# A change to a kernel

A Trainium2 kernel in raw Bass. Each change is traced through the code before it is run; then its result is given, and at the end why.

## The inputs

The reference program's inputs, by name, type and shape:

~~~text
x: float32 [2, 1024, 256]
cond_256: float32 [2, 64]
L0_cond_q_right: float32 [4, 64]
L0_cond_spectral_gate: float32 [1, 1, 1, 64]
L1_cond_Wq: float32 [256, 256]
L1_cond_Wk: float32 [256, 256]
L1_cond_Wv: float32 [256, 256]
L1_cond_Wo: float32 [256, 256]
L1_cond_g1w: float32 [256, 64]
L1_cond_g1b: float32 [256]
L1_cond_b1w: float32 [256, 64]
L1_cond_b1b: float32 [256]
L1_cond_g2w: float32 [256, 64]
L1_cond_g2b: float32 [256]
L1_cond_b2w: float32 [256, 64]
L1_cond_b2b: float32 [256]
L1_cond_gate_w: float32 [1024, 256]
L1_cond_hid_w: float32 [1024, 256]
L1_cond_out_w: float32 [256, 1024]
~~~

## The kernel

This version passes the check below. Parts that the changes do not touch are left out, as marked.

~~~python
import concourse.bass as bass
from concourse import mybir
from contextlib import ExitStack
P = 128
BATCH, SEQ, D = 2, 1024, 256
HEADS, DH = 16, 16
HIDDEN = 1024
QUAT = D // 4
DT = 64
TOK = BATCH * SEQ
NT = TOK // P
CT = 4
CW = CT * P
NCH = NT // CT
BCH = NCH // BATCH
KT = D // P
GH = 4
NG = BATCH * HEADS // GH
LT = SEQ // P
HALF = 512
NHALF = SEQ // HALF
QT = HALF // P
VW = DH + 1
Q_PARTS = (0, 0, 1)
K_PARTS = (0, 1, 0)
PROD_ROWS = DH * len(K_PARTS)
ALL_ROWS = PROD_ROWS + 2
ROWS = 64
PAIRS = GH // 2
# ... lines 30 to 36 stand in the diff
DIRECT = 2
COEFS = 39
QEPS, NEPS = 1e-8, 1e-6
def build(nc, xt, cond, coef, wt, gwt, ft, out):
# ... lines 41 to 43 left out
    with ctx:
        def sb(name, shape, dt, scope=None):
            return (scope or ctx).enter_context(nc.sbuf_tensor(name, shape, dt))
        def sem(name):
            return ctx.enter_context(nc.semaphore(name))
        ident = sb("ident", [P, P], f32)
        x1 = sb("x1", [P, NT, D], f32)
        attn = sb("attn", [P, NT, D], f32)
        wo_hi, wo_lo = (sb(f"wo_{s}", [P, KT, D], f32r) for s in ("hi", "lo"))
        gb = sb("gb", [P, BATCH, 8], f32)
        sumsq = sb("sumsq", [P, 2, NT], f32)
        ms = sb("ms", [P, 2, NT], f32)
        inv_rms = sb("inv_rms", [P, 2, NT], f32)
        neg_half = sb("neg_half", [P, CT], f32)
        squares = sb("squares", [P, 2, D], bf16)
# ... lines 59 to 61 left out
        o_raw = sb("o_raw", [P, CT, GH, VW], f32)
# ... lines 63 to 88 left out
        prob = [sb(f"prob{i}", [P, HALF], f32, scope_b) for i in range(PR)]
        ot = sb("ot", [P, HALF], f32, scope_b)
# ... lines 91 to 95 left out
        at_hi = sb("at_hi", [P, KT, CW], f32r, scope_b)
        at_lo = sb("at_lo", [P, KT, CW], f32r, scope_b)
        xs2 = sb("xs2", [P, CT, D], f32, scope_b)
        yn_f = sb("yn_f", [P, KT, CW], f32, scope_b)
        yn_hi = [sb(f"yn_hi{i}", [P, KT, CW], f32r, scope_b) for i in range(BCH)]
        yn_lo = [sb(f"yn_lo{i}", [P, KT, CW], f32r, scope_b) for i in range(BCH)]
# ... lines 102 to 108 left out
        psum = ctx.enter_context(nc.psum_tensor("psum", [P, 8, 512], f32))
        scr_qk = nc.dram_tensor("scr_qk", (2, 2, D, TOK), f32, kind="Internal").ap()
        scr_max = nc.dram_tensor("scr_max", (NG * NHALF, 2, GH * QT, P), f32, kind="Internal").ap()
        plan, bank_total = {}, [0] * 8
        before = {}
# ... lines 114 to 119 left out
        NSTEP = NG * NHALF * LT
        UNITS = NG * GH * LT
        GU = GH * LT
        HU = GH * QT
        T_AT = 2
        def unit(u):
            half, pair, t, e = u % GU // HU, u % HU // (2 * QT), u % (2 * QT) // 2, u % 2
            return u // GU, e, pair, half * QT + t
# ... lines 128 to 144 stand in the diff
        def side_items(step):
# ... lines 146 to 153 stand in the diff
            return items
        last_output = ("O", NG * NHALF - 1)
        max_no = {}
        for item in [("max", u) for u in range(HU + LEAD)] + [i for step in range(NSTEP) for i in max_items(step)]:
# ... lines 158 to 166 stand in the diff
        early = [("W", 0), ("L0", 0), ("SC", 0), ("L0", 1), ("xs_T", 0), ("SC", 1), ("L0", 2),
                 ("QK", 0, 0), ("QK", 0, 1), ("xs_T", 1), ("W", 1), ("SC", 2)]
        early += [("SEL", w, pair, 0) for pair in range(PAIRS) for w in (1, 0)]
        early += [("QK", 1, 0), ("QK", 1, 1), ("V", 0, 0), ("V", 0, 1)]
        early += [("SEL", w, pair, 1) for pair in range(PAIRS) for w in (1, 0)]
        tail = [("L0", 3), ("SC", 3), ("QK", 0, 2), ("QK", 0, 3), ("xs_T", 2), ("V", 1, 0), ("V", 1, 1),
# ... lines 173 to 183 stand in the diff
        def direct(c, j):
            return c < BCH and j < DIRECT
        qk_tiles = [step[1:] for step in prep if step[0] == "QK"]
        qk_no = {tile: i for i, tile in enumerate(qk_tiles)}
        rest_no = {tile: i for i, tile in enumerate(tile for tile in qk_tiles if not direct(*tile))}
# ... lines 189 to 195 left out
        for step in prep:
# ... lines 197 to 218 left out
        for step in fin:
# ... lines 220 to 247 left out
        ms_ready = sem("ms_ready")
        inv_ready = sem("inv_ready")
# ... lines 250 to 259 left out
        max_filled = [sem(f"max_filled{e}") for e in range(2)]
        max_used = sem("max_used")
        ones_loaded = sem("ones_loaded")
        o_cleared = sem("o_cleared")
# ... lines 264 to 269 stand in the diff
        nmax_hi_ready = sem("nmax_hi_ready")
# ... lines 271 to 284 stand in the diff
        h_hi_ready = sem("h_hi_ready")
        h_lo_ready = sem("h_lo_ready")
        h_used = sem("h_used")
        stored = sem("stored")
        def wait_filled(eng, *key):
            eng.wait_ge(tile_filled, plan[key][0] + 1)
        def wait_evacuated(eng, *key):
            eng.wait_ge(evacuated[plan[key][1]], plan[key][2])
        def wait_bank(eng, *key):
            if before[key]:
                eng.wait_ge(evacuated[plan[key][1]], before[key])
        def bank_of(*key):
            return psum[:, plan[key][1], :]
        def free_sem(*key):
            return evacuated[plan[key][1]]
        def max_slot(item):
# ... lines 301 to 307 stand in the diff
            return gb[:, b, i:i + 1]
        def wait_h_used(eng, n):
            c, ht = ffn_units[n]
            if ht == HT - 1:
                wait_filled(eng, "out", c, CT - 1)
            else:
                eng.wait_ge(h_used, c * (HT - 1) + ht + 1)
        def wait_item(eng, *item):
            eng.wait_ge(max_used, max_no[item] + 1)
# ... lines 317 to 324 stand in the diff
            r, i = n // 2, n % 2
            if r < 4:
# ... lines 327 to 337 stand in the diff
        def wait_preparation(eng):
            wait_filled(eng, *last_use[NCH - 1][1])
            eng.wait_ge(parts_ready, len(rest_no))
            for j in range(4):
                wait_saved(eng, j, NCH - 1)
                wait_saved(eng, j, NCH - 2)
        block = ctx.enter_context(nc.Block())
        @block.sync
        def _(sp):
# ... lines 347 to 370 left out
            def load_stack(g):
                b, hg = g // (NG // BATCH), g % (NG // BATCH)
                if g >= SLOTS:
                    sp.wait_ge(pv_done, (g - SLOTS + 1) * NHALF * LT)
                for j in (hg // 2 * 2, hg // 2 * 2 + 1):
                    for c in range(BCH):
                        wait_saved(sp, j, b * BCH + c)
                ch, tok = slice(hg * GH * DH, (hg + 1) * GH * DH), slice(b * SEQ, (b + 1) * SEQ)
                for w, (stack, parts) in enumerate(((q_st, Q_PARTS), (k_st, K_PARTS))):
                    for i, part in enumerate(parts):
                        src = scr_qk[w, part, ch, tok].rearrange("(p e d) t -> e d p t", e=2, d=DH)
                        for e in range(2):
                            row = ROWS * e + DH * i
                            sp.dma_start(stack[g % SLOTS][row:row + DH, :, :].bitcast(f32), src[e]
                                         ).then_inc(stack_loaded[g % SLOTS], 16)
            def load_max(n):
# ... lines 387 to 390 left out
                src = scr_max[n].rearrange("a (e p t) l -> e a p (t l)", e=2, p=PAIRS)
# ... lines 392 to 395 left out
            for step in prep:
                what, rest = step[0], step[1:]
                if what == "L0" and rest[0] + 2 < NCH:
                    wait_filled(sp, "L0", rest[0], 1)
                    load_x(rest[0] + 2)
                elif what == "QK":
                    save_parts(*rest)
                    if rest == (1, 1):
                        load_stack(1)
                elif step == ("item", ("pair", 0, 1)):
# ... lines 406 to 412 stand in the diff
                load_max(NHALF * g - 1)
                load_max(NHALF * g)
            load_max(NHALF * NG - 1)
            def store(c, first, last):
                for tt in range(first, last):
                    wait_evacuated(sp, "out", c, tt)
                rows = slice((c % BCH) * CW + first * P, (c % BCH) * CW + last * P)
                sp.dma_start(out[c // BCH, rows, :].rearrange("(t p) d -> p t d", p=P),
                             attn[:, c * CT + first:c * CT + last, :]).then_inc(stored, 16)
# ... lines 422 to 425 left out
            sp.wait_ge(stored, 16 * (NCH - 1 + CT))
        @block.gpsimd
        def _(pool):
# ... lines 429 to 438 left out
            nc.gpsimd.memset(v_sb[:, :, :, DH:VW], 1.0).then_inc(consts_ready, 1)
            def low_weights(i):
                pool.wait_ge(w_hi_ready, i + 1)
                hi, lo = (w_hi[:, i, :, :], w_lo[:, i, :, :]) if i < 3 else (wo_hi[:, :, :], wo_lo[:, :, :])
                nc.gpsimd.tensor_tensor(lo, w_raw[:, i, :, :], hi.bitcast(f32), ALU.subtract).then_inc(w_lo_ready, 1)
            def low_part(c):
                for kt in range(KT):
                    pool.wait_ge(xn_hi_ready, KT * c + kt + 1)
                    nc.gpsimd.tensor_tensor(xn_lo[c % 2][:, kt, :], xf[:, kt, :],
                                            xn_hi[c % 2][:, kt, :].bitcast(f32), ALU.subtract
                                            ).then_inc(xn_lo_ready, 1)
            def inverse_root(norm, c):
                pool.wait_ge(ms_ready, NCH * norm + c + 1)
                t = slice(c * CT, (c + 1) * CT)
                nc.gpsimd.tensor_tensor(inv_rms[:, norm, t], ms[:, norm, t], neg_half[:, :], ALU.pow
                                        ).then_inc(inv_ready, 1)
            def add_residuals(c):
# ... lines 456 to 462 stand in the diff
                wait_e_used(pool, "T", n)
                if n:
                    pool.wait_ge(nmax_saved, 16 * n)
                nc.gpsimd.tensor_copy(nmax_t[:, 0, :], nmax_raw[:, :]).then_inc(nmax_hi_ready, 1)
                pool.wait_ge(nmax_hi_ready, n + 1)
                nc.gpsimd.tensor_tensor(nmax_t[:, 1, :], nmax_raw[:, :], nmax_t[:, 0, :].bitcast(f32),
                                        ALU.subtract).then_inc(nmax_split, 1)
# ... lines 470 to 486 left out
            def normalise(n):
# ... lines 488 to 494 left out
                ).then_inc(o_normed, 1)
            wait_preparation(pool)
            for step in range(NSTEP):
                if step in fw_steps:
# ... lines 499 to 502 left out
                    nc.gpsimd.tensor_tensor(fw_dst(n, 1), f_raw[:, n % 2, :], fw_dst(n, 0).bitcast(f32), ALU.subtract
                                            ).then_inc(fw_ready, 1)
                for item in side_items(step):
                    if item[0] == "O":
# ... lines 507 to 541 stand in the diff
                elif step[0] == "SC":
                    inverse_root(1, step[1])
                elif step[0] == "WO" and step[2] == 1:
                    c = step[1]
                    for pair in range(2):
                        wait_evacuated(pool, "WO", c, pair)
                    add_residuals(c)
                elif step[0] == "y_T":
                    low_part2(step[1], step[2])
                elif step[0] == "F" and 1 <= step[1] <= len(ffn_units):
                    n = step[1] - 1
                    pool.wait_ge(h_hi_ready, n + 1)
                    nc.gpsimd.tensor_tensor(h_lo[n % 3][:, :], h_f[n % 2][:, :], h_hi[n % 3][:, :].bitcast(f32),
                                            ALU.subtract).then_inc(h_lo_ready, 1)
        @block.scalar
        def _(act):
# ... lines 558 to 560 left out
            def sum_squares(norm, t, src):
                n = norm * NT + t
                if n >= 2:
                    act.wait_ge(squares_done, n - 1)
                nc.scalar.activation(squares[:, n % 2, :], src, ACT.Square, accum_out=sumsq[:, norm, t:t + 1]
                                     ).then_inc(squares_done, 1)
            def square_tokens(c):
                for pair in range(2):
                    wait_filled(act, "L0", c, pair)
                    for i in range(2):
                        sum_squares(0, c * CT + 2 * pair + i, bank_of("L0", c, pair)[:, i * D:(i + 1) * D])
            def norm_affine(norm, c, kt):
# ... lines 573 to 582 stand in the diff
                nc.scalar.activation((yn_f if norm else xf)[:, kt, :], bank_of(*key), ACT.Identity,
                                     scale=gb_col(b, norm, 0, kt), bias=gb_col(b, norm, 1, kt)
                                     ).then_inc(free_sem(*key), 1)
            def part1(c, j):
                n = rest_no.get((c, j))
                wait_filled(act, "QK", c, j)
                if c >= (2 if j < DIRECT else 1):
                    wait_saved(act, j, c - (2 if j < DIRECT else 1))
                scale = 1.0 if j % 2 else DH ** -0.5
                nc.scalar.activation(qk_parts[part_buffer(c, j)][:, 0, :], bank_of("QK", c, j), ACT.Copy, scale=scale
                                     ).then_inc(part1_ready, 1)
                if n is not None:
                    if n >= 3:
                        act.wait_ge(parts_ready, n - 2)
                    nc.scalar.activation(qk_rest[n % 3][:, :], bank_of("QK", c, j), ACT.Copy, scale=scale
                                         ).then_inc(free_sem("QK", c, j), 1)
            def copy_maxima(n, src):
                if n:
                    act.wait_ge(nmax_split, n)
                return nc.scalar.activation(nmax_raw[:, :], src[0:HU, 0:P], ACT.Copy)
            for step in prep:
# ... lines 604 to 616 left out
                elif what == "SC" and rest[0] >= DVE_CHUNKS:
# ... lines 618 to 622 left out
                    for i in range(CT):
                        n = c * CT + i
                        last = nc.scalar.activation(xs[c % 2][:, i, :], x1[:, n, :], ACT.Copy,
                                                    scale=inv_rms[:, 0, n:n + 1])
# ... lines 627 to 647 left out
                                         ACT.Copy).then_inc(free_sem("V", c, pair), 1)
                elif step == ("item", ("T", 0)):
                    wait_filled(act, "T", 0)
                    copy_maxima(0, bank_of("T", 0)).then_inc(free_sem("T", 0), 1)
            def copy_outputs(n, src):
                if n:
                    act.wait_ge(o_normed, n)
                o = src.rearrange("p (t h d) -> p t h d", t=CT, h=GH)
                return nc.scalar.activation(o_raw[:, :, :, :], o[:, :, :, 0:VW], ACT.Copy)
            def copy_o_bank(o, part):
                cols = slice(part * (HALF // 2), (part + 1) * (HALF // 2))
                if part:
                    act.wait_ge(pv_done, LT * (o + 1))
                else:
                    act.wait_ge(o_half_done, o + 1)
                    if o:
                        act.wait_ge(side_filled, side_no["O", o - 1] + 1)
                nc.scalar.activation(ot[:, cols], O_BANK[:, cols], ACT.Copy).then_inc(o_copied, 1)
# ... lines 666 to 715 stand in the diff
                        act.wait_ge(fw_ready, 2 * r)
                    act.dma_start(f_raw[:, :, :].rearrange("p a n -> p (a n)"), ft[:, r, :]).then_inc(f_loaded, 16)
            def high_hidden(n):
                wait_evacuated(act, "hid", n)
                if n >= 3:
                    wait_h_used(act, n - 3)
                nc.scalar.activation(h_hi[n % 3][:, :], h_f[n % 2][:, :], ACT.Copy).then_inc(h_hi_ready, 1)
            for step in fin:
                what, rest = step[0], step[1:]
                if what == "O":
                    wait_filled(act, *step)
                    copy_outputs(rest[0], bank_of(*step)).then_inc(free_sem(*step), 1)
                elif what == "a_T":
                    c, kt = rest
                    wait_filled(act, "a_T", c, kt)
                    nc.scalar.activation(at_hi[:, kt, :], bank_of("a_T", c, kt), ACT.Copy).then_inc(at_hi_ready, 1)
# ... lines 732 to 749 left out
        def _(dve):
# ... lines 751 to 781 left out
            for k, (a, b, op) in enumerate(((1, 2, ALU.add), (3, 2, ALU.subtract), (1, 3, ALU.subtract),
                                            (2, 1, ALU.subtract))):
                last = nc.vector.tensor_tensor(tmp[:, :, k:k + 1], r(a), r(b), op)
# ... lines 785 to 800 left out
            for b in range(BATCH):
# ... lines 802 to 804 left out
                last = nc.vector.tensor_tensor(gb[:, b, :], gb[:, b, :], qc[:, 7:15], ALU.add)
            last.then_inc(gb_ready, 1)
            def mean_squares(norm, c):
                t = slice(c * CT, (c + 1) * CT)
                nc.vector.tensor_scalar(ms[:, norm, t], sumsq[:, norm, t], 1.0 / D, NEPS, ALU.mult, ALU.add
                                        ).then_inc(ms_ready, 1)
            def scale_tokens(norm, c, src, dst, ready):
                dve.wait_ge(inv_ready, NCH * norm + c + 1)
                for i in range(CT):
                    n = c * CT + i
                    last = nc.vector.tensor_scalar(dst[:, i, :], src[:, n, :], inv_rms[:, norm, n:n + 1], None,
                                                   ALU.mult)
                last.then_inc(ready, 1)
            def copy_tokens(c):
                for pair in range(2):
                    t = c * CT + 2 * pair
                    dve.wait_ge(squares_done, t + 2)
                    nc.vector.tensor_copy(x1[:, t:t + 2, :], bank_of("L0", c, pair).rearrange("p (t d) -> p t d", t=2)
                                          ).then_inc(free_sem("L0", c, pair), 1)
            def item_of_max_slot(item):
                what, n = item[0], item[1]
                slot = max_slot(item)
                dve.wait_ge(max_filled[unit(item[1])[1]], item[1] // 2 + 1)
                if what == "max":
                    b, (_, e, pair, t) = n // HU % 2, unit(n)
# ... lines 830 to 835 stand in the diff
                    dve.wait_ge(o_normed, n)
                nc.vector.reciprocal(rsum[:, :, :, :], o_raw[:, :, :, DH:VW]).then_inc(rsum_ready, 1)
            for step in prep:
                what, rest = step[0], step[1:]
                if what == "L0" and rest[0] < NCH - 1:
                    copy_tokens(rest[0])
                elif what == "SC":
# ... lines 843 to 845 left out
                    dve.wait_ge(squares_done, CT * (c + 1))
                    mean_squares(0, c)
                    if c < DVE_CHUNKS:
                        for pair in range(2):
                            wait_evacuated(dve, "L0", c, pair)
# ... lines 851 to 862 left out
                elif what == "QK" and direct(*rest):
# ... lines 864 to 866 left out
                    nc.vector.scalar_tensor_tensor(out=parts[:, 1, :], in0=bank_of("QK", c, j),
                                                   scalar=1.0 if j % 2 else DH ** -0.5,
                                                   in1=parts[:, 0, :].bitcast(f32), op0=ALU.mult, op1=ALU.subtract
                                                   ).then_inc(free_sem("QK", c, j), 1)
                elif what == "SEL" and rest[0] == 1:
                    _, pair, c = rest
                    wait_filled(dve, *step)
                    nc.vector.tensor_scalar(k_st[0][:, pair, c * CW:(c + 1) * CW], bank_of(*step), ones_col[:, 0:1], None,
                                            ALU.add).then_inc(free_sem(*step), 1)
# ... lines 876 to 880 left out
            nc.vector.memset(O_BANK, 0.0).then_inc(o_cleared, 1)
            for s in range(NSTEP):
                for i, item in enumerate(max_items(s)):
# ... lines 884 to 891 stand in the diff
                    reciprocal_sums(rest[0])
# ... lines 893 to 899 stand in the diff
                if what == "WO":
                    c, pair = rest
                    t = c * CT + 2 * pair
                    wait_filled(dve, "WO", c, pair)
                    nc.vector.tensor_tensor(attn[:, t:t + 2, :], bank_of("WO", c, pair).rearrange("p (t d) -> p t d", t=2),
                                            x1[:, t:t + 2, :], ALU.add).then_inc(free_sem("WO", c, pair), 1)
                    continue
                if what == "SC":
                    c = rest[0]
                    dve.wait_ge(squares_done, NT + CT * (c + 1))
# ... lines 910 to 912 left out
                if what == "y_T":
                    c, kt = rest
                    wait_evacuated(dve, "y_T", c, kt)
# ... lines 916 to 933 left out
        def _(pe):
# ... lines 935 to 952 left out
            def split_product(dst, stationary, moving, first=True, last=True):
                passes = [(s, m) for (sh, sl), (mh, ml) in zip(stationary, moving)
                          for s, m in ((sl, mh), (sh, ml), (sh, mh))]
                for i, (s, m) in enumerate(passes):
                    ins = nc.tensor.matmul(dst, s, m, start=first and i == 0, stop=last and i == len(passes) - 1)
# ... lines 958 to 981 left out
            def do_pair(*units):
                items = [("max", u) for u in units]
# ... lines 984 to 1003 left out
            def transpose_maxima(n, dst):
                wait_item(pe, "max", HU * n + HU - 1)
                return nc.tensor.transpose(dst[0:HU, 0:P], nmax[:, n % 2, :, :, :].rearrange("p e a t -> p (e a t)"),
                                           ident[:, :])
            def transpose_outputs(n, dst):
                pe.wait_ge(o_copied, 2 * (n + 1))
                return blocks(dst, [ot[:, t * P:(t + 1) * P] for t in range(CT)])
# ... lines 1011 to 1019 stand in the diff
                elif what == "O":
                    last = transpose_outputs(n, dst)
# ... lines 1022 to 1028 stand in the diff
                    last = blocks(dst, y_blocks(item[2]))
                last.then_inc(side_filled, 1)
            def scores(s, i):
                g, half, kt = s // (NHALF * LT), s // LT % NHALF, s % LT
# ... lines 1033 to 1051 stand in the diff
                        pe.wait_ge(o_cleared, 1)
                if kt == LT - 1 and part == 1:
                    pe.wait_ge(o_copied, 2 * (s // LT) + 1)
# ... lines 1055 to 1063 stand in the diff
            for step in prep:
                what, rest = step[0], step[1:]
                if what == "L0":
                    c = rest[0]
# ... lines 1068 to 1070 left out
                    for pair in range(2):
                        wait_bank(pe, "L0", c, pair)
# ... lines 1073 to 1075 left out
                                last = nc.tensor.matmul(bank_of("L0", c, pair)[:, i * D:(i + 1) * D],
                                                        x_t[c % 2][:, kt, t * P:(t + 1) * P], rot[:, kt, :],
                                                        start=kt == 0, stop=kt == KT - 1)
# ... lines 1079 to 1084 left out
                elif what == "QK":
# ... lines 1086 to 1090 left out
                    cols = slice((j // 2) * P, (j // 2 + 1) * P)
# ... lines 1092 to 1115 left out
                elif step == ("item", ("T", 0)):
                    wait_bank(pe, "T", 0)
                    transpose_maxima(0, bank_of("T", 0)).then_inc(tile_filled, 1)
# ... lines 1119 to 1123 left out
            pe.wait_ge(w_lo_ready, 4)
            for s in range(NSTEP + 1):
                items = max_items(s) if s < NSTEP else []
                pair = len(items) >= 2 and items[0][0] == items[-1][0] == "max"
# ... lines 1128 to 1133 stand in the diff
                    if pair:
                        max_around(items[0], s, (2, 3))
                    else:
                        for i in (2, 3):
                            scores(s, i)
                for item in side_items(s) if s < NSTEP else []:
                    do_side(item)
                if s >= 1:
                    values(s - 1, 1)
                if s + 1 < NSTEP:
                    if pair:
                        max_around(items[-1], s + 1, (0, 1))
# ... lines 1146 to 1152 stand in the diff
                    transposes(("a_T", *rest), attn_blocks(*rest))
                    continue
                if what == "WO":
                    c, pair = rest
                    for kt in range(KT):
                        wait_evacuated(pe, "a_T", c, kt)
                    wait_bank(pe, "WO", c, pair)
                    project_out(bank_of("WO", c, pair), pair).then_inc(tile_filled, 1)
                    continue
                if what == "y_T":
                    c, kt = rest
                    pe.wait_ge(ys_ready, c + 1)
# ... lines 1165 to 1169 left out
                if what != "F":
                    continue
                n = rest[0]
                if n == OUT_LAG:
                    pe.wait_ge(max_used, len(max_no))
# ... lines 1175 to 1184 stand in the diff
                        split_product(bank_of(name, n),
                                      [(fw_hi[:, w, kt, cols], fw_lo[:, w, kt, cols]) for kt in range(KT)],
                                      [(yn_hi[c][:, kt, :], yn_lo[c][:, kt, :]) for kt in range(KT)]
                                      ).then_inc(tile_filled, 1)
                if n >= OUT_LAG:
                    m = n - OUT_LAG
                    c, ht = ffn_units[m]
                    pe.wait_ge(h_lo_ready, m + 1)
                    for tt in range(CT):
# ... lines 1194 to 1196 left out
                        ins = split_product(bank_of("out", c, tt)[:, 0:D], [(h_hi[m % 3][:, t], h_lo[m % 3][:, t])],
                                            [(fo_hi[:, ht, :], fo_lo[:, ht, :])], ht == 0, ht == HT - 1)
                        if ht == HT - 1:
                            ins.then_inc(tile_filled, 1)
                    if ht < HT - 1:
                        ins.then_inc(h_used, 1)
def layouts(x, q_right, gate, wq, wk, wv, wo, norm_w, norm_b, cond, gate_w, hid_w, out_w):
    import numpy as _np
    def turned(w):
        rows, cols = w.shape
# ... lines 1207 to 1224 left out
def kernel(**inputs):
# ... lines 1226 to 1237 left out
    for name, value in laid.items():
        arrays[f"in_{name}"] = _np.ascontiguousarray(value)
        args.append(nc.dram_tensor(f"in_{name}", value.shape, _mybir.dt.from_np(value.dtype), kind="ExternalInput").ap())
    args.append(nc.dram_tensor("out_x", (BATCH, SEQ, D), _mybir.dt.float32, kind="ExternalOutput").ap())
# ... lines 1242 to 1244 left out
~~~

## The check

Each version is built for the chip and then run in the instruction-level simulator with its race detector on. The run must end, and the outputs must be finite and agree with the reference within bounds. A version can fail by a data race, a semaphore race, a deadlock, NaN or inf, wrong values, a read of memory that it has not written, or a refusal by the build. The simulator fills memory that was never written with NaN and refuses most reads of bytes that still belong to an earlier tile.

## Change 1, to the kernel above

~~~diff
--- before.py
+++ after.py
@@ -30,7 +30,7 @@
 SLOTS = 3
 EB = 3
 PR = 8
-LEAD = 12
+LEAD = 10
 HT = HIDDEN // P
 DVE_CHUNKS = 3
 DVE_NORMS = 2
@@ -128,17 +128,14 @@
         def head_rows(e, n):
             return slice(ROWS * e, ROWS * e + n)
         HEAD_ORDER = ((0, 0), (0, 1), (1, 0), (1, 1))
-        half_done = NSTEP // BATCH
-        placed = {half_done + d: item for d, item in (
-            (-4, ("a_T", 0, 0)), (-3, ("a_T", 0, 1)), (-1, ("WO", 0, 0)), (2, ("WO", 0, 1)),
-            (5, ("a_T", 1, 0)), (7, ("a_T", 1, 1)), (10, ("WO", 1, 0)), (13, ("WO", 1, 1)),
-            (15, ("y_T", 0, 0)), (18, ("y_T", 0, 1)), (23, ("y_T", 1, 0)), (26, ("y_T", 1, 1)))}
+        WIDE = (UNITS - HU - LEAD) // 2 + 2
+        EW = EB + 4
+        placed = {WIDE: [("a_T", 0, 0), ("a_T", 0, 1)], WIDE + 1: [("WO", 0, 0)], WIDE + 2: [("WO", 0, 1)],
+                  WIDE + 3: [("a_T", 1, 0), ("a_T", 1, 1)], WIDE + 4: [("WO", 1, 0)],
+                  WIDE + 5: [("WO", 1, 1), ("y_T", 0, 0)], WIDE + 6: [("y_T", 0, 1)],
+                  WIDE + 8: [("y_T", 1, 0)], WIDE + 9: [("y_T", 1, 1)]}
         fw_loads = {8 * r + 4: r for r in range(6)}
         fw_steps = {8 * r + 7 + i: 2 * r + i for r in range(6) for i in range(2)}
-        square_steps = {half_done + 1: (0, 0), half_done + 4: (0, 1), half_done + 12: (1, 0), half_done + 15: (1, 1)}
-        mean_steps = {half_done + 6: 0, half_done + 17: 1}
-        cuts = [placed[step] for step in sorted(placed) if placed[step][0] != "WO"]
-        cut_no = {item: i for i, item in enumerate(cuts)}
         def max_items(step):
             first = HU + LEAD + 2 * step
             return [("max", first), ("max", first + 1)] if first < UNITS else []
@@ -146,8 +143,7 @@
             items = []
             if step % LT == 1 and step > LT:
                 items.append(("O", step // LT - 1))
-            if step in placed:
-                items.append(placed[step])
+            items += placed.get(step, [])
             first = HU + LEAD + 2 * step
             if first % HU == T_AT and first // HU - 1 < NG * NHALF:
                 items.append(("T", first // HU - 1))
@@ -158,9 +154,11 @@
             max_no[item] = len(max_no)
         e_no = {("S", 0, 0): 0, ("S", 0, 1): 1}
         for step in range(NSTEP):
-            for item in ([("S", step, 2), ("S", step, 3)] + side_items(step)
-                         + [("S", step + 1, i) for i in range(2) if step + 1 < NSTEP]):
+            for item in ([("S", step, i) for i in (2, 3) if step <= WIDE] + side_items(step)
+                         + [("S", step + 1, i) for i in range(2 if step < WIDE else GH) if step + 1 < NSTEP]):
                 e_no[item] = len(e_no)
+        wide_no = e_no["S", WIDE, 2]
+        by_vector = [n for item, n in e_no.items() if n >= wide_no and item[0] != "S"]
         side_no = {}
         for item in [i for step in range(NSTEP) for i in side_items(step)]:
             side_no[item] = len(side_no)
@@ -173,11 +171,12 @@
                 ("QK", 1, 2), ("QK", 1, 3), ("xs_T", 3)] + qkv(2) + qkv(3)
         pending = [("pair", u, u + 1) for u in range(0, HU + LEAD, 2)]
         pending.insert((HU + T_AT) // 2, ("T", 0))
-        alone = [("SC", 3), ("QK", 1, 2), ("xs_T", 2), ("xs_T", 3)]
+        paired = {("L0", 3), ("QK", 0, 2), ("QK", 0, 3), ("V", 1, 0), ("QK", 1, 2), ("xs_T", 3)}
+        paired |= {(w, c, j) for c in range(2, NCH) for w, j in (("QK", 1), ("QK", 3), ("V", 1))}
         prep = early + [("switch",), ("item", pending.pop(0))]
         for what in tail:
             prep.append(what)
-            if pending and what not in alone:
+            if what in paired:
                 prep.append(("item", pending.pop(0)))
                 if prep[-1][1][0] == "T":
                     prep.append(("item", pending.pop(0)))
@@ -264,6 +263,7 @@
         scores_filled = [sem(f"scores_filled{e}") for e in range(2)]
         side_filled = sem("side_filled")
         e_used = sem("e_used")
+        v_used = sem("v_used")
         pv_done = sem("pv_done")
         o_copied = sem("o_copied")
         o_half_done = sem("o_half_done")
@@ -271,14 +271,11 @@
         nmax_split = sem("nmax_split")
         rsum_ready = sem("rsum_ready")
         o_normed = sem("o_normed")
-        wo_added = sem("wo_added")
         at_hi_ready = sem("at_hi_ready")
         squares_done = sem("squares_done")
         x12_ready = sem("x12_ready")
         ys_ready = sem("ys_ready")
         yn_hi_ready = sem("yn_hi_ready")
-        cut_hi_ready = sem("cut_hi_ready")
-        cut_ready = sem("cut_ready")
         fw_hi_ready = sem("fw_hi_ready")
         fw_ready = sem("fw_ready")
         yn_lo_ready = sem("yn_lo_ready")
@@ -301,7 +298,11 @@
             s = 2 * (max_no[item] % 2)
             return psum[:, s:s + 2, :]
         def e_bank(*item):
-            return psum[:, 4 + e_no[item] % EB, :]
+            n = e_no[item]
+            if n < wide_no:
+                return psum[:, 4 + n % EB, :]
+            k = (n - wide_no) % EW
+            return psum[:, k if k < 4 else 4 + (wide_no + k - 4) % EB, :]
         O_BANK = psum[:, 7, :]
         def gb_col(b, norm, off, kt):
             i = 4 * norm + 2 * off + kt
@@ -317,8 +318,12 @@
         def wait_e_used(eng, *item):
             if item in (("T", 0), last_output):
                 wait_evacuated(eng, *item)
+            elif e_no[item] in by_vector:
+                eng.wait_ge(v_used, by_vector.index(e_no[item]) + 1)
             else:
-                eng.wait_ge(e_used, e_no[item] + 1)
+                eng.wait_ge(e_used, scalar_tiles(e_no[item] + 1))
+        def scalar_tiles(n):
+            return n - sum(v < n for v in by_vector)
         def last_o_of(c):
             return NHALF * (NG // BATCH * (c // BCH + 1) - 1) + c % BCH
         def fw_dst(n, part):
@@ -327,11 +332,6 @@
                 return (fw_hi, fw_lo)[part][:, r // 2, r % 2, i * 512:i * 512 + 512]
             ht = 4 * (r - 4) + 2 * i
             return (fo_hi, fo_lo)[part][:, ht:ht + 2, :].rearrange("p a d -> p (a d)")
-        def wait_cut(eng, *item):
-            eng.wait_ge(cut_ready, cut_no[item] + 1)
-        def cut_dst(item, part):
-            hi_lo = (at_hi, at_lo) if item[0] == "a_T" else (yn_hi[item[1]], yn_lo[item[1]])
-            return hi_lo[part][:, item[2], :]
         def wait_saved(eng, j, c):
             count = c // 2 + 1 if j < DIRECT else c + 1
             eng.wait_ge(parts_saved[part_buffer(c, j)], 16 * count)
@@ -406,7 +406,7 @@
                     copy_ones()
                 elif step == ("item", ("T", 0)):
                     load_max(0)
-                    load_stack(2)
+            load_stack(2)
             for g in range(1, NG):
                 if SLOTS <= g + 1 < NG:
                     load_stack(g + 1)
@@ -456,7 +456,7 @@
                 t = slice(c * CT, (c + 1) * CT)
                 nc.gpsimd.tensor_tensor(x1[:, t, :], x1[:, t, :], attn[:, t, :], ALU.add).then_inc(x12_ready, 1)
             def low_part2(c, kt):
-                pool.wait_ge(yn_hi_ready, KT * (c - BCH) + kt + 1)
+                pool.wait_ge(yn_hi_ready, KT * c + kt + 1)
                 nc.gpsimd.tensor_tensor(yn_lo[c][:, kt, :], yn_f[:, kt, :], yn_hi[c][:, kt, :].bitcast(f32),
                                         ALU.subtract).then_inc(yn_lo_ready, 1)
             def split_maxima(n):
@@ -507,35 +507,12 @@
                         normalise(item[1])
                     elif item[0] == "T":
                         split_maxima(item[1])
-                    elif item[0] == "WO":
+                    elif item[0] == "WO" and item[2] == 1:
                         wait_e_used(pool, *item)
-                        t = item[1] * CT + 2 * item[2]
-                        nc.gpsimd.tensor_tensor(attn[:, t:t + 2, :], attn[:, t:t + 2, :], x1[:, t:t + 2, :], ALU.add
-                                                ).then_inc(wo_added, 1)
-                if step in mean_steps:
-                    c = mean_steps[step]
-                    pool.wait_ge(squares_done, NT + CT * (c + 1))
-                    nc.gpsimd.tensor_scalar(ms[:, 1, c * CT:(c + 1) * CT], sumsq[:, 1, c * CT:(c + 1) * CT],
-                                            1.0 / D, NEPS, ALU.mult, ALU.add).then_inc(ms_ready, 1)
-                    inverse_root(1, c)
-                    pool.wait_ge(inv_ready, NCH + c + 1)
-                    t = slice(c * CT, (c + 1) * CT)
-                    if c:
-                        wait_e_used(pool, "y_T", c - 1, 1)
-                    nc.gpsimd.tensor_tensor(xs2[:, :, :], attn[:, t, :],
-                                            inv_rms[:, 1, t].unsqueeze(2).to_broadcast([P, CT, D]), ALU.mult
-                                            ).then_inc(ys_ready, 1)
-                    pool.wait_ge(ys_ready, c + 1)
-                    add_residuals(c)
-                    pool.wait_ge(x12_ready, c + 1)
-                item = placed.get(step)
-                if item in cut_no:
-                    n = cut_no[item]
-                    wait_e_used(pool, *item)
-                    nc.gpsimd.tensor_copy(cut_dst(item, 0), yn_f[:, n % 2, :]).then_inc(cut_hi_ready, 1)
-                    pool.wait_ge(cut_hi_ready, n + 1)
-                    nc.gpsimd.tensor_tensor(cut_dst(item, 1), yn_f[:, n % 2, :], cut_dst(item, 0).bitcast(f32),
-                                            ALU.subtract).then_inc(cut_ready, 1)
+                        inverse_root(1, item[1])
+                        add_residuals(item[1])
+                    elif item[0] == "y_T":
+                        low_part2(item[1], item[2])
             for step in fin:
                 if step == last_output:
                     normalise(step[1])
@@ -573,10 +550,8 @@
                 b = c // BCH
                 key = ("y_T" if norm else "xs_T", c, kt)
                 act.wait_ge(gb_ready, 1)
-                if norm and c == BCH:
-                    act.wait_ge(cut_ready, len(cuts))
-                elif norm:
-                    act.wait_ge(yn_lo_ready, KT * (c - BCH - 1) + kt + 1)
+                if norm:
+                    act.wait_ge(yn_lo_ready, KT * (c - 1) + kt + 1)
                 elif c:
                     act.wait_ge(xn_lo_ready, KT * (c - 1) + kt + 1)
                 wait_filled(act, *key)
@@ -666,50 +641,24 @@
             def side_item(item):
                 act.wait_ge(side_filled, side_no[item] + 1)
                 src = e_bank(*item)
-                if item[0] == "T":
-                    ins = copy_maxima(item[1], src)
-                elif item[0] == "O":
-                    ins = copy_outputs(item[1], src)
-                elif item[0] == "WO":
-                    t = item[1] * CT + 2 * item[2]
-                    ins = nc.scalar.activation(attn[:, t:t + 2, :], src.rearrange("p (t d) -> p t d", t=2), ACT.Copy)
-                else:
-                    i = cut_no[item]
-                    if i == 0:
-                        wait_preparation(act)
-                    if i >= 2:
-                        wait_cut(act, *cuts[i - 2])
-                    if item[0] == "y_T":
-                        ins = nc.scalar.activation(yn_f[:, i % 2, :], src, ACT.Identity,
-                                                   scale=gb_col(item[1] // BCH, 1, 0, item[2]),
-                                                   bias=gb_col(item[1] // BCH, 1, 1, item[2]))
-                    else:
-                        ins = nc.scalar.activation(yn_f[:, i % 2, :], src, ACT.Copy)
+                ins = copy_maxima(item[1], src) if item[0] == "T" else copy_outputs(item[1], src)
                 ins.then_inc(e_used, 1)
             wait_filled(act, *last_use[NCH - 1][1])
             act.wait_ge(w_lo_ready, 4)
             for s in range(NSTEP + 1):
-                if s == NSTEP:
-                    copy_o_bank(s // LT - 1, 0)
-                else:
-                    for h in range(GH):
-                        if s and s % LT == 0 and h == PAIRS:
-                            copy_o_bank(s // LT - 1, 0)
-                        e, pair = HEAD_ORDER[h]
-                        act.wait_ge(scores_filled[e], PAIRS * s + pair + 1)
-                        if s >= PR // GH and h == 0:
-                            act.wait_ge(pv_done, s - PR // GH + 1)
-                        nc.scalar.activation(prob[(GH * s + h) % PR][:, :], e_bank("S", s, h), ACT.Exp
-                                             ).then_inc(e_used, 1)
-                if s and s % LT == 0:
+                for h in range(GH if s < NSTEP else 0):
+                    if s and s % LT == 0 and h == PAIRS and s < WIDE:
+                        copy_o_bank(s // LT - 1, 0)
+                    e, pair = HEAD_ORDER[h]
+                    act.wait_ge(scores_filled[e], PAIRS * s + pair + 1)
+                    if s >= PR // GH and h == 0:
+                        act.wait_ge(pv_done, s - PR // GH + 1)
+                    nc.scalar.activation(prob[(GH * s + h) % PR][:, :], e_bank("S", s, h), ACT.Exp
+                                         ).then_inc(e_used, 1)
+                if s and s % LT == 0 and s < WIDE:
                     copy_o_bank(s // LT - 1, 1)
-                for item in side_items(s) if s < NSTEP else []:
+                for item in side_items(s) if s < WIDE else []:
                     side_item(item)
-                if s in square_steps:
-                    c, pair = square_steps[s]
-                    act.wait_ge(wo_added, 2 * c + pair + 1)
-                    for i in range(2):
-                        sum_squares(1, c * CT + 2 * pair + i, attn[:, c * CT + 2 * pair + i, :])
                 if s in fw_loads:
                     r = fw_loads[s]
                     if r:
@@ -830,6 +779,48 @@
                     t %= QT
                     nc.vector.tensor_reduce(out=nmax[:, b, e, pair, t:t + 1], in_=slot, axis=AX.XY, op=ALU.max,
                                             negate=True).then_inc(max_used, 1)
+            def late_item(item):
+                what, c = item[0], item[1]
+                dve.wait_ge(side_filled, side_no[item] + 1)
+                src = e_bank(*item)
+                if what == "O":
+                    dve.wait_ge(o_normed, c)
+                    o = src.rearrange("p (t h d) -> p t h d", t=CT, h=GH)
+                    nc.vector.tensor_copy(o_raw[:, :, :, :], o[:, :, :, 0:VW]).then_inc(v_used, 1)
+                    reciprocal_sums(c)
+                elif what == "a_T":
+                    kt = item[2]
+                    nc.vector.tensor_copy(at_hi[:, kt, :], src).then_inc(at_hi_ready, 1)
+                    dve.wait_ge(at_hi_ready, KT * c + kt + 1)
+                    nc.vector.tensor_tensor(at_lo[:, kt, :], src, at_hi[:, kt, :].bitcast(f32), ALU.subtract
+                                            ).then_inc(v_used, 1)
+                elif what == "WO":
+                    t = c * CT + 2 * item[2]
+                    nc.vector.tensor_tensor(attn[:, t:t + 2, :], src.rearrange("p (t d) -> p t d", t=2),
+                                            x1[:, t:t + 2, :], ALU.add).then_inc(v_used, 1)
+                    wait_e_used(dve, *item)
+                    for i in range(2):
+                        n = NT + t + i
+                        dve.wait_ge(squares_done, n - 1)
+                        nc.vector.scalar_tensor_tensor(out=squares[:, n % 2, :], in0=attn[:, t + i, :], scalar=1.0,
+                                                       in1=attn[:, t + i, :], op0=ALU.mult, op1=ALU.mult,
+                                                       accum_out=sumsq[:, 1, t + i:t + i + 1]).then_inc(squares_done, 1)
+                    if item[2] == 1:
+                        dve.wait_ge(squares_done, NT + CT * (c + 1))
+                        mean_squares(1, c)
+                        scale_tokens(1, c, attn, xs2, ys_ready)
+                else:
+                    kt = item[2]
+                    if c:
+                        dve.wait_ge(yn_lo_ready, KT * (c - 1) + kt + 1)
+                    nc.vector.tensor_scalar(yn_f[:, kt, :], src, gb_col(c // BCH, 1, 0, kt), gb_col(c // BCH, 1, 1, kt),
+                                            ALU.mult, ALU.add).then_inc(v_used, 1)
+                    wait_e_used(dve, *item)
+                    nc.vector.tensor_copy(yn_hi[c][:, kt, :], yn_f[:, kt, :]).then_inc(yn_hi_ready, 1)
+            def copy_o_bank_late(o):
+                dve.wait_ge(pv_done, LT * (o + 1))
+                dve.wait_ge(side_filled, side_no["O", o - 1] + 1)
+                nc.vector.tensor_copy(ot[:, :], O_BANK).then_inc(o_copied, 2)
             def reciprocal_sums(n):
                 wait_e_used(dve, "O", n)
                 if n:
@@ -884,8 +875,16 @@
                     if i == 1 and s % LT == 2 and s > LT:
                         reciprocal_sums(s // LT - 1)
                     item_of_max_slot(item)
-                if s % LT == 2 and s > LT and len(max_items(s)) < 2:
+                if s % LT == 2 and s > LT and len(max_items(s)) < 2 and s < WIDE:
                     reciprocal_sums(s // LT - 1)
+                if s == WIDE:
+                    wait_preparation(dve)
+                if s >= WIDE:
+                    if s % LT == 0:
+                        copy_o_bank_late(s // LT - 1)
+                    for item in side_items(s):
+                        late_item(item)
+            copy_o_bank_late(NSTEP // LT - 1)
             for step in fin:
                 what, rest = step[0], step[1:]
                 if what == "O":
@@ -893,7 +892,7 @@
                     continue
                 if what == "a_T":
                     c, kt = rest
-                    dve.wait_ge(at_hi_ready, KT * (c - BCH) + kt + 1)
+                    dve.wait_ge(at_hi_ready, KT * c + kt + 1)
                     nc.vector.tensor_tensor(at_lo[:, kt, :], bank_of("a_T", c, kt), at_hi[:, kt, :].bitcast(f32),
                                             ALU.subtract).then_inc(free_sem("a_T", c, kt), 1)
                     continue
@@ -1011,9 +1010,20 @@
             def attn_blocks(c, kt):
                 pe.wait_ge(o_normed, last_o_of(c) + 1)
                 return a_blocks(c, kt)
+            def wait_e_bank(n):
+                if n < wide_no:
+                    if n >= EB:
+                        pe.wait_ge(e_used, n - EB + 1)
+                    return
+                if n < wide_no + 4:
+                    pe.wait_ge(max_used, len(max_no))
+                pe.wait_ge(e_used, scalar_tiles(n - EW + 1))
+                behind = sum(v <= n - EW for v in by_vector)
+                if behind:
+                    pe.wait_ge(v_used, behind)
             def do_side(item):
                 what, n = item[0], item[1]
-                pe.wait_ge(e_used, e_no[item] - EB + 1)
+                wait_e_bank(e_no[item])
                 dst = e_bank(*item)
                 if what == "T":
                     last = transpose_maxima(n, dst)
@@ -1022,7 +1032,7 @@
                 elif what == "a_T":
                     last = blocks(dst, attn_blocks(n, item[2]))
                 elif what == "WO":
-                    wait_cut(pe, "a_T", n, 1)
+                    wait_e_used(pe, "a_T", n, 1)
                     last = project_out(dst, item[2])
                 else:
                     pe.wait_ge(ys_ready, n + 1)
@@ -1033,19 +1043,18 @@
                 n = e_no["S", s, i]
                 e, pair = HEAD_ORDER[i]
                 rows = head_rows(e, ALL_ROWS)
-                if n >= EB:
-                    pe.wait_ge(e_used, n - EB + 1)
+                wait_e_bank(n)
                 if s % LT == 0 and i == 0:
                     pe.wait_ge(max_loaded[NHALF * (g % SLOTS) + half], 16 * 2 * (g // SLOTS + 1))
                 nc.tensor.matmul(e_bank("S", s, i), k_st[g % SLOTS][rows, pair, kt * P:(kt + 1) * P],
                                  q_st[g % SLOTS][rows, pair, half * HALF:(half + 1) * HALF],
                                  start=True, stop=True).then_inc(scores_filled[e], 1)
-            def values(s, part):
+            def values(s, part=None):
                 g, kt = s // (NHALF * LT), s % LT
                 b, hg = g // (NG // BATCH), g % (NG // BATCH)
-                cols = slice(part * (HALF // 2), (part + 1) * (HALF // 2))
-                pe.wait_ge(e_used, e_no["S", s, 3] + 1)
-                if kt == 0 and part == 0:
+                cols = slice(0, HALF) if part is None else slice(part * (HALF // 2), (part + 1) * (HALF // 2))
+                wait_e_used(pe, "S", s, 3)
+                if kt == 0 and part != 1:
                     if s:
                         pe.wait_ge(o_copied, 2 * (s // LT))
                     else:
@@ -1055,9 +1064,9 @@
                 for i, (e, pair) in enumerate(HEAD_ORDER):
                     h = 2 * pair + e
                     last = nc.tensor.matmul(O_BANK[32 * h:32 * h + VW, cols], v_sb[:, b * LT + kt, hg * GH + h, :],
-                                            prob[(GH * s + i) % PR][:, cols], start=kt == 0 and part == 0,
+                                            prob[(GH * s + i) % PR][:, cols], start=kt == 0 and part != 1,
                                             stop=kt == LT - 1, skip_group_check=True)
-                if part == 1:
+                if part != 0:
                     last.then_inc(pv_done, 1)
                 elif kt == LT - 1:
                     last.then_inc(o_half_done, 1)
@@ -1128,6 +1137,18 @@
                 if s == 0:
                     for i in range(2):
                         scores(s, i)
+                if s >= WIDE:
+                    if s == WIDE:
+                        for i in (2, 3):
+                            scores(s, i)
+                    values(s - 1)
+                    if s < NSTEP:
+                        for item in side_items(s):
+                            do_side(item)
+                    if s + 1 < NSTEP:
+                        for i in (0, 2, 1, 3):
+                            scores(s + 1, i)
+                    continue
                 if s >= 1:
                     values(s - 1, 0)
                 if s < NSTEP:
@@ -1146,7 +1167,8 @@
                     else:
                         for i in (0, 1):
                             scores(s + 1, i)
-            pe.wait_ge(e_used, len(e_no))
+            pe.wait_ge(e_used, scalar_tiles(len(e_no)))
+            pe.wait_ge(v_used, len(by_vector))
             for step in fin:
                 what, rest = step[0], step[1:]
                 if what == "a_T":
@@ -1175,10 +1197,9 @@
                 if n < len(ffn_units):
                     c, ht = ffn_units[n]
                     if n == 0:
-                        pe.wait_ge(cut_ready, len(cuts))
                         pe.wait_ge(fw_ready, len(fw_steps))
-                    if ht == 0 and c >= BCH:
-                        pe.wait_ge(yn_lo_ready, KT * (c - BCH + 1))
+                    if ht == 0:
+                        pe.wait_ge(yn_lo_ready, KT * (c + 1))
                     cols = slice(ht * P, (ht + 1) * P)
                     for w, name in enumerate(("gate", "hid")):
                         wait_bank(pe, name, n)
~~~

### Trace

1. Hunks in order:
   - LEAD 12→10.
   - WIDE, EW and a list-valued `placed`; `square_steps`, `mean_steps` and `cuts` removed.
   - `side_items` adds lists; `e_no` is renumbered; `wide_no` and `by_vector` are new.
   - `paired` replaces `alone`.
   - Semaphore v_used is added; wo_added, cut_hi_ready and cut_ready are removed.
   - `e_bank` uses 7 banks (0-6) late; `wait_e_used` splits between v_used and e_used.
   - `load_stack(2)` moves after the SP prep loop.
   - Pool loses the mean, scale and split work (xs2, at/yn hi and lo), keeps `inverse_root` and `add_residuals`, now in the WO item with item[2] == 1, and gains `low_part2`.
   - ScalarE loses late side items, squares, late O-bank copies and `wait_preparation(act)`.
   - DVE gains `late_item` and `copy_o_bank_late`.
   - PE gains `wait_e_bank`, whole-width `values`, and a late branch; fin counts are shifted by BCH.

2. Constants. NSTEP = 128, UNITS = 256, HU = 16. WIDE = (256-16-10)//2+2 = 117, EW = 7. `max_items(s)` needs 26+2s < 256, so its last step is 114. T items come at s%8 = 4; the last is T15 at step 116 (first = 258), before WIDE. O14 is at 121. Placed steps: 117 a_T00,a_T01; 118 WO00; 119 WO01; 120 a_T10,a_T11; 121 WO10; 122 WO11,y_T00; 123 y_T01; 125 y_T10; 126 y_T11.

3. Do pending prep items run out exactly? `range(0, 26, 2)` gives 13 pairs, plus T0 at index 9, so 14. Pops: one after the switch, 12 entries of `paired`, and one extra after T: 14. The six explicit entries are in the printed tail; the qkv entries are built on unseen lines. The printed counts agree.

4. `load_stack(2)` later: stack 2 is first needed for unit 64, reached at step 19. The SP prep loop's visible work waits on nothing from the main steps, so no cycle appears.

5. Tile numbers from `wide_no`: S(117,2)=0, S(117,3)=1, a_T00=2, a_T01=3, S118=4..7, WO00=8, S119=9..12, WO01=13, S120=14..17, a_T1x=18,19, S121=20..23, O14=24, WO10=25, S122=26..29, WO11=30, y_T00=31, S123=32..35, y_T01=36. Tile 0 takes bank 0 after `max_used` reaches `len(max_no)`. Tile 4 takes bank 4+wide_no%3, last held by tile -3, and waits for `scalar_tiles(n - EW + 1)`, which covers it. Tile 7 returns to bank 0 after tile 0 is used. Issuing scores as 0,2,1,3 only changes the order of waits; ScalarE consumes in number order. The banks close.

6. O bank. ScalarE copies o = 0..13 and gives 28 increments of `o_copied`. At s = 120 DVE waits for `pv_done` ≥ 120 and for O13 to be filled, then adds 2, making 30. PE's `values(120)` waits for exactly 30, and `copy_o_bank_late(15)` makes 32. Whole-width values use start at kt = 0, one head per quadrant. The Trainium skill's PSUM page makes the cleared zero region bank × quadrants written, so heads do not clear each other.

7. Scope b: `wait_preparation(dve)` stands at s = 117, before at_hi is written. ScalarE's fin writes follow PE's fin tiles, issued after `v_used` reaches `len(by_vector)`, so the removed act wait is covered through DVE.

8. `squares_done`: ScalarE gives 16, and DVE waited for CT*(c+1) = 16 in SC 3. DVE n = 16..23 wait n-1 each and bring it to 24; DVE waits for 24 before `mean_squares(1, 1)`. The buffer parity and handover close. attn is covered by `wait_e_used(dve, *item)`.

9. at_hi reuse: a_T10 is evacuated after `side_filled` for a_T10, and PE issued WO01 earlier. The Trainium skill's TensorE page says matmuls complete in program order, so WO01's reads are over. yn_f reuse waits for `yn_lo_ready` at KT*(c-1)+kt+1. Both close.

10. xs2 is a single [P, CT, D] buffer. Who reads chunk 0, and who writes chunk 1? The removed pool block had `if c: wait_e_used(pool, "y_T", c - 1, 1)` before writing xs2; that wait is gone with it. Now DVE, in WO with item[2] == 1, runs `scale_tokens(1, c, attn, xs2, ys_ready)`. For c = 0 this is at step 119: `ys_ready` = 1. For c = 1 it is WO11 at step 122.
    PE issues WO11, then y_T00 (still step 122), then scores for 123, then `values(122)`, then y_T01 at step 123. Both y_T transposes wait for `ys_ready` ≥ 1 and belong to chunk 0. The body of `y_blocks` is left out, but the removed wait and the `ys_ready` protocol fix xs2 as its source.

11. Does any other wait order DVE's chunk-1 writes after y_T00 and y_T01? Inside WO11 DVE waits for `side_filled` at WO11's own number (one below y_T00's), its own `v_used`, `squares_done` 18..24, and `inv_ready` ≥ 6. Pool's `inverse_root(1, 1)` waits for `ms_ready` ≥ 6 and for WO11's `v_used`; neither depends on a y_T item. Pool meets WO11 before y_T00. The converse fails too: y_T01 is tile 36, whose bank wait reaches only tile 29, and `ys_ready` ≥ 1 is long met. So PE's reads of chunk 0 and DVE's four writes are unordered both ways. If the writes win, y_T01 also transposes chunk 1's values as chunk 0's.

12. Remaining places. `wait_e_used(pe, "a_T", 0, 1)` needs `v_used` ≥ 2, supplied at step 117 on DVE. y_T00 needs `ys_ready` ≥ 1 from step 119. O14 needs `o_normed` ≥ 14, from O13's normalise. No cycle appears. The increment by 2 and `accum_out` on `scalar_tensor_tensor` are unusual; the Trainium skill does not say that either is refused.

13. Forecast: the banks, semaphore counts and handovers hold on the printed lines. The xs2 overwrite has no ordering on any schedule, so the race detector should report it against the y_T reads, ahead of any comparison of values. The leading alternative is a build objection to the new DVE instruction.

Verdict before the run: it fails with a data race (chance of passing: 6 in 100).

### Result

The version failed with a data race.

~~~text
RaceCondition: Single-core race (core 0)
WRITE(xs2) without proper synchronization with prior op READ(xs2) which is PE instruction #2369, but this WRITE is only synchronized with PE instructions through #2368.
Prior Instruction I-6999 :  PE Matmult wait:S[ys_ready]>=1 out=[dt.float32@psum_set+1536:[[4096, 128], [1, 128]]] in=[dt.float32@ident_set:[[128, 128], [1, 128]], dt.float32@xs2_set:[[1024, 128], [1, 128]]] start_tensor_calc=True stop_tensor_calc=True is_transpose=True tile_size=(128, 128) tile_position=(0, 0) 
Current Instruction I-3148 : DVE TensorScalarPtr wait:S[inv_ready]>=6 out=[dt.float32@xs2_set:[[1024, 128], [1, 256]]] in=[dt.float32@attn_set+1024:[[4096, 128], [1, 256]], dt.float32@inv_rms_set+20:[[32, 128], [1, 1]]] op0=AluOpType.mult reverse0=False op1=AluOpType.bypass reverse1=False apply_transpose=False is_tensor_scalar_addr=False is_scalar_tensor_tensor=False is_tensor_tensor_scan=False negate_second_output=False 
~~~

## Trying a fix

Steps 10 and 11 found this: PE #2369 transposes from `xs2` into bank 3 (`psum_set+1536`) after `ys_ready` ≥ 1, the y_T00 read, while DVE's `inv_ready` ≥ 6 write is chunk 1's `scale_tokens`. DVE needs y_T01 filled; its own evacuation count would deadlock.

~~~diff
--- before.py
+++ after.py
@@ -809,4 +809,6 @@
                         dve.wait_ge(squares_done, NT + CT * (c + 1))
                         mean_squares(1, c)
+                        if c:
+                            dve.wait_ge(side_filled, side_no["y_T", c - 1, 1] + 1)
                         scale_tokens(1, c, attn, xs2, ys_ready)
                 else:
~~~

`side_filled` follows the last chunk-0 transpose, so both y_T reads precede the overwrite. DVE stops inside WO11, but tile 36 needs used tiles only through 29, and WO11's `v_used`, `ms_ready` and squares are already posted, so PE can reach y_T01. Chunk 1's y_T reads are already ordered by their side items. The risks are a fault hidden behind this race, in the left-out final phase or in the new `accum_out` sums. Passing is likelier than not. Chance of passing: 77 in 100.

The patched version passed the check.

The run confirms that the added wait removes the race, with no deadlock; the patched version was not run on a chip. It cures the fault: PE's count for `y_T 0,1` follows both reads of chunk 0. It gives up DVE's freedom to go on past that point: chunk 1's scaling and DVE's evacuation of `y_T 0,0` now come after PE has filled `y_T 0,1`. A second `xs2` buffer would avoid that at the cost of space.

## Why change 1 failed

The deciding rule is the Trainium skill's architecture page's: engines run in parallel unless a semaphore orders them, and unsynced access to the same memory is a hazard. Before the change, Pool's `if c: wait_e_used(pool, "y_T", c - 1, 1)` protected `xs2`. A chip could transpose chunk 1's tokens as chunk 0's (not run); `y_T 0,1`, issued later, is likely the more exposed.

The trace in hindsight. The forecast was right and for the right cause. Steps 10 and 11 decided it: the lost wait, then the missing order in both directions. One detail in step 11 is false: "`squares_done` 18..24". For `WO 1,1` t = 6, so n = 22 and 23, and the waits are for 21, 22 and then 24; the conclusion stands. Step 10 inferred the source of `y_blocks`, whose body is left out; the message's `xs2_set` operand confirms it. Step 3 rested on left-out qkv entries. The patched version's pass settles step 12's doubt about `accum_out` and the increment by 2 for the build and simulator only.

To carry over. When work on a single shared buffer moves to another engine and its old block is deleted, list the deleted block's waits. For each overwrite, check that the remaining waits, directly or through other engines, order it after the last read of the previous contents. If the engine that overwrites evacuates the reader's tile only later in its own order, its own evacuation count would deadlock; a count that follows the read without needing that evacuation, such as the fill count, serves.
